# A change to a kernel

A Trainium2 kernel in raw Bass. Each change is traced through the code before it is run; then its result is given, and at the end why.

## The inputs

From the reference program:

~~~python
kernel_name = 'mk_decoder_postln_d1_seqx_r8_0e14db'
~~~

The reference program's inputs, by name, type and shape:

~~~text
x: float32 [32, 56, 128]
ctx_1024: float32 [32, 1500, 128]
L0_attn_w_attn: float32 [128, 384]
L0_attn_b_attn: float32 [384]
L0_attn_w_proj: float32 [128, 128]
L0_attn_b_proj: float32 [128]
L0_xattn_wq: float32 [128, 128]
L0_xattn_wk: float32 [128, 128]
L0_xattn_wv: float32 [128, 128]
L0_xattn_wo: float32 [128, 128]
L0_xattn_rel_bias: float32 [32, 16]
L0_ffn_w1_w: float32 [512, 128]
L0_ffn_w1_s: float32 [512]
L0_ffn_w2_w: float32 [512, 128]
L0_ffn_w2_s: float32 [512]
L0_ffn_h1_w: float32 [512, 512]
L0_ffn_h1_s: float32 [512]
L0_ffn_h2_w: float32 [512, 512]
L0_ffn_h2_s: float32 [512]
L0_ffn_w3_w: float32 [128, 512]
L0_ffn_w3_s: float32 [128]
~~~

## The kernel

This version passes the check below. Parts that the changes do not touch are left out, as marked.

~~~python
from contextlib import ExitStack
import numpy as np
import concourse.bass as bass
from concourse import mybir
F32 = mybir.dt.float32
BF16 = mybir.dt.bfloat16
ALU = mybir.AluOpType
ACT = mybir.ActivationFunctionType
AX = mybir.AxisListType
B, T, C, S = 32, 56, 128, 1500
H, DH = 16, 8
HID = 512
P = 128
EPS = 1e-5
TOK = B * T
GB = 8
NG = B // GB
GT = GB * T
TT = 2 * T
NTG = GT // TT
PAIRS = H // 2
SLOTS = 6
KRUNS = (3, 2, 1)
QPART = (0, 0, 0, 1, 1, 2)
ROWS = 2 * SLOTS * DH
C_ROW = ROWS
M_ROW = ROWS + 3
AUG = ROWS + 6
HT = H * T
HALF = HT // 2
ST = -(-S // P)
CH = 500
NCH = S // CH
RING = 3
BODY = 6
TRIPS = 4
NEAR = 146
URANGE = NEAR + T - 1
VG = 6
A_COLS, B_COLS = 3 * T, 2 * T
PIECES = 5
MASKED = -10000000000.0
LOWEST = -3.0e38
def st_rows(j):
# ... lines 45 to 136 stand in the diff
        smx, ssum, srec = sb("smx", [T, NG, GB]), sb("ssum", [T, NG, GB]), sb("srec", [T, NG, GB])
        stats, mv = sb("stats", [TT, NG, NTG, 6]), sb("mv", [TT, NG, NTG, 2])
# ... lines 139 to 144 stand in the diff
        s_s, s_sm, s_sub, s_e, s_p = (sem(n) for n in ("s", "sm", "sub", "e", "p"))
# ... lines 146 to 182 stand in the diff
                        pe.wait_ge(s_ke, g)
                        pe.wait_ge(s_ve, g)
                    xg = xt[:, g * GT:(g + 1) * GT]
                    nc.tensor.matmul(ps[:, 0, 0:GT], wqkv[:, 0:C], xg, start=True, stop=True).then_inc(s_q, 1)
                    nc.tensor.matmul(ps[:, 1, 0:GT], wqkv[:, C:2 * C], xg, start=True, stop=True).then_inc(s_k, 1)
                    for b in range(GB):
                        mm = nc.tensor.matmul(ps[0:T, 2 + b // 4, (b % 4) * C:(b % 4 + 1) * C],
                                              xt[:, g * GT + b * T:g * GT + (b + 1) * T], wqkv[:, 2 * C:3 * C],
                                              start=True, stop=True)
                    mm.then_inc(s_v, 1)
                if st == 1:
# ... lines 194 to 197 left out
                    for b in range(GB):
                        mm = nc.tensor.matmul(ps[0:T, 4, b * T:(b + 1) * T], qt[:, g, b * T:(b + 1) * T],
                                              kt[:, g, b * T:(b + 1) * T], start=True, stop=True)
                    mm.then_inc(s_s, 1)
                if st == 2:
# ... lines 203 to 208 stand in the diff
                if st == 3:
                    pe.wait_ge(s_pte, g + 1)
# ... lines 211 to 218 stand in the diff
                    pe.wait_ge(s_oe, g + 1)
                    if g:
                        pe.wait_ge(s_ye, g)
                    for i in range(NTG):
                        mm = nc.tensor.matmul(ps[0:TT, 7, i * C:(i + 1) * C], at[:, g, i * TT:(i + 1) * TT],
                                              wproj[:, :], start=True, stop=True)
                    mm.then_inc(s_y, 1)
                if st == 5:
# ... lines 227 to 230 left out
                    for i in range(NTG):
                        mm = nc.tensor.transpose(ps[:, 5, i * TT:(i + 1) * TT], m.x1[:, g * NTG + i, :],
                                                 m.ident[0:TT, 0:TT])
                    mm.then_inc(s_x1t, 1)
                if st == 6:
                    pe.wait_ge(s_x1e, g + 1)
                    pe.wait_ge(s_sm, NG)
                    if g:
                        pe.wait_ge(s_qr, g)
# ... lines 240 to 247 stand in the diff
                if st == 1:
                    act.wait_ge(s_sub, g + 1)
                    nc.scalar.activation(sc[:, g, :, :], sc[:, g, :, :], ACT.Exp).then_inc(s_e, 1)
                if st == 3:
                    act.wait_ge(s_o, g + 1)
                    nc.scalar.copy(at[:, g, :], ps[:, 6, 0:GT]).then_inc(s_oe, 1)
                if st == 4:
                    act.wait_ge(s_var, g + 1)
                    act.wait_ge(s_xb, 1)
                    nc.scalar.activation(sd[:, g, :], mv[:, g, :, 1], ACT.Sqrt, bias=eps[:, 0:1]).then_inc(s_sd, 1)
                if st == 5:
                    act.wait_ge(s_x1t, g + 1)
                    nc.scalar.copy(x1t[:, g, :], ps[:, 5, 0:GT]).then_inc(s_x1e, 1)
                if st == 6:
                    act.wait_ge(s_qx, g + 1)
                    nc.scalar.copy(qpart[:, 0, g * GT:(g + 1) * GT], ps[:, 4, 0:GT]).then_inc(s_q1, 1)
        @block.vector
        def _(dve):
            count = [0]
            def link(ins):
# ... lines 268 to 282 stand in the diff
                    nc.vector.scalar_tensor_tensor(
                        out=scg, in0=ps[0:T, 4, 0:GT].rearrange("p (b s) -> p b s", b=GB), scalar=float(C) ** -0.5,
                        in1=mask[:, :].unsqueeze(1).broadcast_to([T, GB, T]), op0=ALU.mult, op1=ALU.add).then_inc(s_sm, 1)
                    dve.wait_ge(s_sm, g + 1)
                    link(nc.vector.tensor_reduce(smx[:, g, :], scg, AX.X, ALU.max))
                    nc.vector.tensor_tensor(scg, scg, bc(smx), ALU.subtract).then_inc(s_sub, 1)
                if st == 2:
                    dve.wait_ge(s_e, g + 1)
                    link(nc.vector.tensor_reduce(ssum[:, g, :], scg, AX.X, ALU.add))
# ... lines 292 to 294 left out
                    nc.vector.tensor_copy(pt[:, g, :], ps[0:T, 5, 0:GT]).then_inc(s_pte, 1)
                if st == 4:
                    dve.wait_ge(s_y, g + 1)
                    dve.wait_ge(s_xb, 2)
                    nc.vector.tensor_tensor(res[:, g, :, :].rearrange("p i c -> p (i c)"), ps[0:TT, 7, :],
                                            res[:, g, :, :].rearrange("p i c -> p (i c)"),
                                            ALU.add).then_inc(s_ye, 1)
# ... lines 302 to 321 left out
def cross_attention_block(nc, d, m):
    with ExitStack() as ctx:
        sem = lambda n: ctx.enter_context(nc.semaphore("ca_" + n))
        sb = lambda n, sh, dt=F32: ctx.enter_context(nc.sbuf_tensor(n, sh, dt))
        wk, wv = sb("wk", [C, C]), sb("wv", [C, C])
        sel = sb("sel", [P, 2, P])
        ctxt = sb("ctxt", [C, RING, S])
        k_left, kpart = sb("k_left", [C, S]), sb("kpart", [C, 3, S], BF16)
# ... lines 330 to 336 left out
        pv_ps = ctx.enter_context(nc.psum_tensor("pv_ps", [P, 512], F32))
        misc = ctx.enter_context(nc.psum_tensor("misc", [P, 512], F32))
        s_w = sem("w")
        s_ctx = [sem(f"ctx{r}") for r in range(RING)]
        s_kw, s_q = [sem(f"kw{i}") for i in range(3)], [sem(f"q{r}") for r in range(RING)]
        s_kl = [sem(f"kl{r}") for r in range(RING)]
        s_md = [sem(f"md{r}") for r in range(2)]
        s_mx, s_st, s_kp, s_vp, s_nt, s_pv, s_dn = (sem(n) for n in ("mx", "st", "kp", "vp", "nt", "pv", "dn"))
        s_k1, s_kf, s_k2, s_ve, s_ex, s_xr, s_nr, s_dr = (
            sem(n) for n in ("k1", "kf", "k2", "ve", "ex", "xr", "nr", "dr"))
        s_kr, s_k3, s_np = sem("kr"), sem("k3"), sem("np")
        s_mr, s_nb, s_nm, s_rc, s_xh = (sem(n) for n in ("mr", "nb", "nm", "rc", "xh"))
        block = ctx.enter_context(nc.Block())
        def batch(g, u):
            return BODY * g + u
        def run(iteration):
            def whole(eng):
                for b in range(FIRST, 2):
                    iteration(0, b)
                with eng.Fori(0, TRIPS) as g:
                    for k in range(BODY):
                        iteration(g, 2 + k)
                for b in range(2 + BODY * TRIPS, B + 1):
                    iteration(0, b)
# ... lines 361 to 372 stand in the diff
                4: ("v", 0, 1), 5: ("v", 1, 1), 6: ("nmt", 0, 1), 7: ("v", 2, 1)}
        NM, K2, REC_A, REC_B, XH = M0 - 1, 6, 4, 5, 7
        def max_items(g, u, j):
            for i in range(2):
                lag, n = (1, 2 * (j + ST - M0) + i) if j < M0 else (2, 2 * (j - M0) + i)
                if live(g, u + lag):
# ... lines 379 to 385 stand in the diff
                user = misc_user(g, uu, jj)
                if user:
# ... lines 388 to 394 stand in the diff
                        pe.wait_ge(s_dr if kind == "den" else s_nr, n + 1)
                    return
        @block.tensor
        def _(pe):
            pe.wait_ge(s_w, 16 * 4)
            def scores(g, u, j):
                if j == 0:
                    pe.wait_ge(s_md[u % 2], filled(g, u, 2, 48))
                wait(pe, s_ex, batch(g, u) * ST + j - 1)
# ... lines 404 to 410 stand in the diff
                lag, n, c, p = item
# ... lines 412 to 418 stand in the diff
                                 start=True, stop=True).then_inc(s_mx, 1)
            def values_a(g, u, j):
                n = batch(g, u)
                wait(pe, s_ex, n * ST + j + 1)
                if j == 0:
                    wait(pe, s_xr, n)
                    wait(pe, s_ve, 3 * n + 3)
                K = st_rows(j)
                for q in range(4):
                    nc.tensor.matmul(pv_ps[32 * q:32 * q + 32, 0:A_COLS],
                                     m.vals[0:K, u % 2, j, 32 * q:32 * q + 32],
                                     e_sb[0:K, j % RING, q * A_COLS:(q + 1) * A_COLS],
                                     start=(j == 0), stop=(j == ST - 1), skip_group_check=True)
            def values_b(g, u, j):
                K = st_rows(j)
                for i in range(2):
                    q = i + 2 * (j % 2)
                    off = 4 * A_COLS + i * B_COLS
                    mm = nc.tensor.matmul(pv_ps[32 * q:32 * q + 32, A_COLS:A_COLS + B_COLS],
# ... lines 438 to 440 left out
                mm.then_inc(s_pv, 1)
# ... lines 442 to 483 left out
        def _(dve):
            def iteration(g, u):
                b = batch(g, u)
                for j in range(ST):
                    if j < 2 and live(g, u):
                        dve.wait_ge(s_st, b * ST + j + 1)
                        if j == 0:
                            t, near = st_ps[:, 0, :, 0:HALF], m.near_t0[:, :].rearrange("p (a c) -> p a c", a=2)
                        else:
                            t = st_ps[0:NEAR - P, 1, :, 0:HALF].rearrange("p a (h t) -> p a h t", t=T)
                            t = t[:, :, :, T - NEAR + P:T]
                            near = m.near_t1[:, :].rearrange("p (a h t) -> p a h t", a=2, t=T)
                            near = near[:, :, :, T - NEAR + P:T]
                        nc.vector.tensor_tensor(t, t, near, ALU.add).then_inc(s_nb, 1)
                    for lag, n, c, p in max_items(g, u, j):
                        dve.wait_ge(s_mx, (b + lag) * CHUNKS + n + 1)
                        r = (u + lag) % 2
                        ins = nc.vector.tensor_reduce(cmax[:, r, c, p:p + 1],
                                                      max_ps[0:TT, n % 2, (NEAR if c == 0 else 0):CH],
                                                      AX.X, ALU.max)
                        if c == 0:
                            ins = nc.vector.tensor_tensor_reduce(
                                out=near_out[:, n % 2, :], in0=max_ps[0:TT, n % 2, 0:NEAR], in1=m.near_nat[:, p, :],
                                scale=1.0, scalar=LOWEST, op0=ALU.add, op1=ALU.max, accum_out=cmax[:, r, NCH, p:p + 1])
                        ins.then_inc(s_mr, 1)
                    if j == NM and live(g, u + 1):
                        dve.wait_ge(s_mr, (b + 2) * CHUNKS)
                        wait(dve, s_nt, b + 1)
                        nc.vector.tensor_reduce(nmax[:, :], cmax[:, (u + 1) % 2, :, :].rearrange("q c p -> q p c"),
                                                AX.X, ALU.max, negate=True).then_inc(s_nm, 1)
                    if live(g, u - 1):
                        if j == REC_A:
                            dve.wait_ge(s_dr, b)
                            nc.vector.reciprocal(rec[:, 0:A_COLS], den[:, 0:A_COLS]).then_inc(s_rc, 1)
                        if j == REC_B:
                            nc.vector.reciprocal(rec[:, A_COLS:A_COLS + B_COLS],
                                                 den[:, A_COLS:A_COLS + B_COLS]).then_inc(s_rc, 1)
                        if j == XH:
                            dve.wait_ge(s_rc, 2 * b)
                            nc.vector.tensor_tensor(m.xh[:, :, bass.ds((b - 1) * T, T)],
                                                    x_sb[:, :].rearrange("p (i t) -> p i t", i=PIECES),
                                                    rec[:, :].rearrange("p (i t) -> p i t", i=PIECES),
                                                    ALU.mult).then_inc(s_xh, 1)
            run(iteration)(dve)
        @block.scalar
        def _(act):
            def v_copy(n, u, c):
                act.wait_ge(s_vp, 3 * n + c + 1)
                src = misc[:, :].rearrange("p (i n) -> p i n", i=4)
                dst = m.vals[:, u % 2, 4 * c:4 * c + 4, :]
                parts = ((P, 0, 4),) if c < 2 else ((P, 0, 3), (st_rows(ST - 1), 3, 4))
# ... lines 535 to 540 left out
                ins.then_inc(s_ve, 1)
            def iteration(g, u):
                b = batch(g, u)
                for j in range(ST):
                    if live(g, u):
# ... lines 546 to 549 left out
                        wait(act, s_pv, w - RING + 1)
                        K = st_rows(j)
                        nc.scalar.activation(e_sb[0:K, j % RING, :].rearrange("p (a c) -> p a c", a=2),
                                             st_ps[0:K, j % 2, :, 0:HALF], ACT.Exp).then_inc(s_ex, 1)
                    if j == 1 and live(g, u - 1):
                        act.wait_ge(s_pv, b * ST)
                        wait(act, s_xh, b - 1)
                        nc.scalar.copy(x_sb[:, :], pv_ps[:, 0:PIECES * T]).then_inc(s_xr, 1)
                    user = misc_user(g, u, j)
                    if user:
# ... lines 560 to 569 stand in the diff
                        if kind == "v":
                            v_copy(n, u + lag, part)
                        if kind == "den":
                            act.wait_ge(s_dn, n + 1)
                            nc.scalar.copy(den[:, :], misc[:, 0:PIECES * T]).then_inc(s_dr, 1)
                        if kind == "nmt":
                            act.wait_ge(s_nt, n + 1)
                            if live(g, u):
# ... lines 578 to 601 stand in the diff
                    nc.gpsimd.tensor_tensor(nm_left[:, :], nm_left[:, :], nmp[:, 0, :],
                                            ALU.subtract).then_inc(s_np, 1)
                    pool.wait_ge(s_np, done + 2)
# ... lines 605 to 621 stand in the diff
                for a in range(2):
                    sp.dma_start(m.qst[a * SLOTS * DH:(a + 1) * SLOTS * DH, u % RING, :, a * T:(a + 1) * T],
                                 d["qslots"][a, :, :, bass.ds(n * T, T)].rearrange(
# ... lines 625 to 671 stand in the diff
    KC = HID // P
    with ExitStack() as ctx:
        sem = lambda n: ctx.enter_context(nc.semaphore("ff_" + n))
        sb = lambda n, sh, dt=F32: ctx.enter_context(nc.sbuf_tensor(n, sh, dt))
        wo = sb("wo", [P, PIECES, C])
        w1, w2, w3 = sb("w1", [C, HID]), sb("w2", [C, HID]), sb("w3", [P, KC, C])
        h1, h2 = sb("h1", [P, KC, HID]), sb("h2", [P, KC, HID])
        scales, s3 = sb("scales", [P, 4, KC]), sb("s3", [TT, C])
        res, x2 = sb("f_res", [TT, NG, NTG, C]), sb("x2", [TT, NG, NTG, C])
        stats, mv = sb("f_stats", [TT, NG, NTG, 6]), sb("f_mv", [TT, NG, NTG, 2])
        sd, rstd, eps = sb("f_sd", [TT, NG, NTG]), sb("f_rstd", [TT, NG, NTG]), sb("f_eps", [TT, 1])
        x2t = sb("x2t", [C, NG, GT])
        gate, ha, hb = sb("gate", [P, 2, GT]), sb("ha", [P, KC, NG, GT]), sb("hb", [P, KC, NG, GT])
        y3, out = sb("y3", [TT, 2, NTG, C]), sb("out_sb", [TT, NG, NTG, C])
        ps = ctx.enter_context(nc.psum_tensor("ff_ps", [P, 8, 512], F32))
        s_ld, s_y, s_ye, s_var, s_sd, s_x2, s_t, s_te = (sem(n) for n in ("ld", "y", "ye", "var", "sd", "x2", "t", "te"))
        s_mm, s_g, s_u, s_h1, s_h2, s_y3, s_y3e = (sem(n) for n in ("mm", "g", "u", "h1", "h2", "y3", "y3e"))
        s_out, s_o, s_ch, s_eps = (sem(n) for n in ("out", "o", "ch", "eps"))
        block = ctx.enter_context(nc.Block())
        NLD = 16 * 11
# ... lines 692 to 704 left out
        def _(sp):
            sp.dma_start(wo[:, :, :], d["wo"]).then_inc(s_ld, 16)
            for dst, src in ((w1, "w1"), (w2, "w2")):
                sp.dma_start(dst[:, :], d[src]).then_inc(s_ld, 16)
            for dst, src in ((w3, "w3"), (h1, "h1"), (h2, "h2")):
                sp.dma_start(dst[:, :, :], d[src].rearrange("(k p) n -> p k n", p=P)).then_inc(s_ld, 16)
            for i in range(4):
                sp.dma_start(scales[:, i, :], d["scales"][i]).then_inc(s_ld, 16)
            sp.dma_start(s3[:, :], d["s3"].broadcast_to([TT, C])).then_inc(s_ld, 16)
            for g in range(NG):
                sp.wait_ge(s_o, g + 1)
                sp.dma_start(d["out"][g * GT:(g + 1) * GT, :].rearrange("(i p) c -> p i c", p=TT),
                             out[:, g, :, :]).then_inc(s_out, 16)
            sp.wait_ge(s_out, 16 * NG)
        @block.gpsimd
        def _(pool):
            nc.gpsimd.memset(eps[:, :], EPS).then_inc(s_eps, 1)
# ... lines 722 to 776 left out
        def _(act):
            act.wait_ge(s_ld, NLD)
            act.wait_ge(s_eps, 1)
            def deviation(g, last=0):
                act.wait_ge(s_var, last + g + 1)
                nc.scalar.activation(sd[:, g, :], mv[:, g, :, 1], ACT.Sqrt, bias=eps[:, 0:1]).then_inc(s_sd, 1)
            def transposed(g):
                act.wait_ge(s_t, g + 1)
                nc.scalar.copy(x2t[:, g, :], ps[:, 1, 0:GT]).then_inc(s_te, 1)
            deviation(0)
            transposed(0)
            for g in range(NG):
                if g + 1 < NG:
                    deviation(g + 1)
                for o in range(KC):
                    n = number["in", g, o, 0]
                    act.wait_ge(s_mm, n + 1)
                    if g * KC + o >= 2:
                        act.wait_ge(s_u, g * KC + o - 1)
                    nc.scalar.activation(gate[:, o % 2, :], ps[:, bank(n), 0:GT], ACT.Silu,
                                         scale=scales[:, 0, o:o + 1]).then_inc(s_g, 1)
                if g + 1 < NG:
                    transposed(g + 1)
            for kind, row, dst, s in (("h1", 2, hb, s_h1), ("h2", 3, ha, s_h2)):
                for g in range(NG):
                    for o in range(KC):
                        n = number[kind, g, o, 0]
                        act.wait_ge(s_mm, n + 1)
                        nc.scalar.activation(dst[:, o, g, :], ps[:, bank(n), 0:GT], ACT.Gelu,
                                             scale=scales[:, row, o:o + 1]).then_inc(s, 1)
            for g in range(NG):
                deviation(g, NG)
        @block.vector
        def _(dve):
# ... lines 811 to 828 left out
            def first(g):
                dve.wait_ge(s_y, g + 1)
                nc.vector.tensor_tensor(res[:, g, :, :].rearrange("p i c -> p (i c)"), ps[0:TT, 0, :],
                                        m.x1[:, g * NTG:(g + 1) * NTG, :].rearrange("p i c -> p (i c)"),
                                        ALU.add).then_inc(s_ye, 1)
                dve.wait_ge(s_ye, g + 1)
                norm(g, x2, s_x2)
            dve.wait_ge(s_ld, NLD)
            first(0)
            for g in range(NG):
                if g + 1 < NG:
                    first(g + 1)
                for o in range(KC):
# ... lines 842 to 844 left out
                    nc.vector.scalar_tensor_tensor(out=ha[:, o, g, :], in0=ps[:, bank(n), 0:GT],
                                                   scalar=scales[:, 1, o:o + 1], in1=gate[:, o % 2, :],
                                                   op0=ALU.mult, op1=ALU.mult).then_inc(s_u, 1)
            for g in range(NG):
                dve.wait_ge(s_y3, g + 1)
                nc.vector.tensor_tensor(y3[:, g % 2, :, :], ps[0:TT, g % 2, :].rearrange("p (i c) -> p i c", i=NTG),
                                        s3[:, :].unsqueeze(1).broadcast_to([TT, NTG, C]), ALU.mult).then_inc(s_y3e, 1)
                dve.wait_ge(s_y3e, g + 1)
                link(nc.vector.tensor_tensor(res[:, g, :, :], y3[:, g % 2, :, :], x2[:, g, :, :], ALU.add))
                norm(g, out, s_o, NG)
def build(nc, d):
    with ExitStack() as ctx:
        sb = lambda n, sh, dt=F32: ctx.enter_context(nc.sbuf_tensor(n, sh, dt))
        m = Shared()
        m.ident = sb("ident_sb", [P, P])
        m.x1 = sb("x1", [TT, NG * NTG, C])
        m.xh = sb("xh", [P, PIECES, TOK])
        with ExitStack() as inner:
            ib = lambda n, sh, dt=F32: inner.enter_context(nc.sbuf_tensor(n, sh, dt))
            m.near_nat = ib("near_nat", [TT, PAIRS, NEAR])
# ... lines 865 to 871 stand in the diff
def _bucket_start():
    return [1, 2, 3, 4, 5, 6, 7, 8, 12, 16, 23, 32, 46, 64, 91]
def _onehot():
    starts = _bucket_start()
    out = np.zeros((32, URANGE), np.float32)
    for u in range(URANGE):
# ... lines 878 to 899 left out
def kernel(x, ctx_1024, L0_attn_w_attn, L0_attn_b_attn, L0_attn_w_proj, L0_attn_b_proj, L0_xattn_wq, L0_xattn_wk,
# ... lines 901 to 904 left out
    x, ctx = np.asarray(x), np.asarray(ctx_1024)
    flat = x.reshape(TOK, C)
# ... lines 907 to 928 left out
    d["skew"] = nc.dram_tensor("skew", (H, T, URANGE), F32, kind="Internal").ap()
    d["qslots"] = nc.dram_tensor("qslots", (2, SLOTS, C // 2, TOK), BF16, kind="Internal").ap()
    d["kparts"] = nc.dram_tensor("kparts", (RING, 2, 3, C // 2, S), BF16, kind="Internal").ap()
# ... lines 932 to 934 left out
~~~

## The check

Each version is built for the chip and then run in the instruction-level simulator with its race detector on. The run must end, and the outputs must be finite and agree with the reference within bounds. A version can fail by a data race, a semaphore race, a deadlock, NaN or inf, wrong values, a read of memory that it has not written, or a refusal by the build. The simulator fills memory that was never written with NaN and refuses most reads of bytes that still belong to an earlier tile. The race detector takes semaphore waits and drains, with what follows from them, as order. Queue order serves between TensorE's matmuls and transposes, except in the row-tile case below; on another engine it does not order a compute instruction's write after an earlier compute instruction's read, whatever the distance. It also counts as data races, when nothing orders them, two engines on one PSUM bank and 32-partition quadrant, reads included; two matmuls from different row tiles of one tiling mode into one bank and quadrant; and two Pool instructions in which different Q7 cores both read or both write the same 16 partitions, the cores being counted from each operand's start partition. A wait on an engine's compute instruction covers its earlier compute instructions. Most reads of SBUF or PSUM bytes last written under another tensor's name are refused, padding included.

## Change 1, to the kernel above

~~~diff
--- before.py
+++ after.py
@@ -45,92 +45,24 @@
     return min(P, S - j * P)
 class Shared:
     pass
-def setup_block(nc, d, m):
-    with ExitStack() as ctx:
-        sem = lambda n: ctx.enter_context(nc.semaphore(n))
-        rel = ctx.enter_context(nc.sbuf_tensor("rel", [32, H], F32))
-        onehot = ctx.enter_context(nc.sbuf_tensor("onehot", [32, URANGE], F32))
-        u_sb = ctx.enter_context(nc.sbuf_tensor("u_sb", [H, URANGE], F32))
-        far = ctx.enter_context(nc.sbuf_tensor("far", [1, H], F32))
-        c_row = ctx.enter_context(nc.sbuf_tensor("c_row", [1, HT], F32))
-        c_rest = ctx.enter_context(nc.sbuf_tensor("c_rest", [1, HT], F32))
-        c_parts = ctx.enter_context(nc.sbuf_tensor("c_parts", [1, 3, HT], BF16))
-        u_ps = ctx.enter_context(nc.psum_tensor("u_ps", [H, 512], F32))
-        t_ps = ctx.enter_context(nc.psum_tensor("t_ps", [P, 2, 512], F32))
-        s_load, s_c, s_cd = sem("su_load"), sem("su_c"), sem("su_cd")
-        s_mem, s_u, s_ue = sem("su_mem"), sem("su_u"), sem("su_ue")
-        s_ud, s_un, s_t, s_te, s_kz = sem("su_ud"), sem("su_un"), sem("su_t"), sem("su_te"), sem("su_kz")
-        s_cr = sem("su_cr")
-        block = ctx.enter_context(nc.Block())
-        @block.sync
-        def _(sp):
-            sp.dma_start(rel[:, :], d["rel_bias"]).then_inc(s_load, 16)
-            sp.dma_start(onehot[:, :], d["onehot"]).then_inc(s_load, 16)
-            sp.dma_start(m.ident[:, :], d["ident"]).then_inc(s_load, 16)
-            sp.dma_start(far[:, :], d["rel_bias"][31:32, :]).then_inc(s_c, 16)
-            sp.wait_ge(s_ue, 1)
-            sp.dma_start(d["skew"], u_sb[:, :].unsqueeze(1).broadcast_to([H, T, URANGE])).then_inc(s_ud, 16)
-            sp.wait_ge(s_ud, 16)
-            flat = d["skew"].rearrange("(p a) t u -> a p (t u)", a=2)
-            for a in range(2):
-                src = flat[a][:, T - 1:T - 1 + T * (URANGE - 1)].rearrange("p (t u) -> t p u", t=T)
-                sp.dma_start(m.near_nat[a * T:(a + 1) * T, :, :], src[:, :, 0:NEAR]).then_inc(s_un, 16)
-            sp.wait_ge(s_mem, 1)
-            sp.wait_ge(s_cd, 3)
-            for r in range(RING):
-                sp.dma_start(m.qst[C_ROW:C_ROW + 3, r, :, :].rearrange("i p c -> i (p c)"),
-                             c_parts[:, :, :]).then_inc(s_kz, 16)
-            sp.wait_ge(s_kz, 16 * RING)
-        @block.gpsimd
-        def _(pool):
-            areas = [(m.qst[:, :, :, :], 0.0)] + [(m.kst[ROWS:P, r, :, :], 0.0) for r in range(RING)]
-            areas += [(m.kst[ROWS:AUG, r, :, :], 1.0) for r in range(RING)]
-            areas += [(m.vals[:, r, :, :], 1.0) for r in range(2)]
-            for n, (area, value) in enumerate(areas):
-                if n:
-                    pool.wait_ge(s_mem, n)
-                nc.gpsimd.memset(area, value).then_inc(s_mem, 1)
-        @block.tensor
-        def _(pe):
-            pe.wait_ge(s_load, 48)
-            nc.tensor.matmul(u_ps[:, 0:URANGE], rel[:, :], onehot[:, :], start=True, stop=True).then_inc(s_u, 1)
-            pe.wait_ge(s_un, 32)
-            for p in range(PAIRS):
-                if p:
-                    pe.wait_ge(s_te, p)
-                nc.tensor.transpose(t_ps[:, 0, 0:TT], m.near_nat[:, p, 0:P], m.ident[0:TT, 0:TT])
-                nc.tensor.transpose(t_ps[0:NEAR - P, 1, 0:TT], m.near_nat[:, p, P:NEAR],
-                                    m.ident[0:TT, 0:TT]).then_inc(s_t, 1)
-        @block.vector
-        def _(dve):
-            dve.wait_ge(s_c, 16)
-            nc.vector.tensor_copy(c_row[:, :].rearrange("o (h t) -> o h t", h=H),
-                                  far[:, :].unsqueeze(2).broadcast_to([1, H, T])).then_inc(s_cr, 1)
-            dve.wait_ge(s_cr, 1)
-            nc.vector.tensor_copy(c_parts[:, 0, :], c_row[:, :]).then_inc(s_cd, 1)
-            dve.wait_ge(s_cd, 1)
-            nc.vector.tensor_tensor(c_rest[:, :], c_row[:, :], c_parts[:, 0, :], ALU.subtract).then_inc(s_cr, 1)
-            dve.wait_ge(s_cr, 2)
-            nc.vector.tensor_copy(c_parts[:, 1, :], c_rest[:, :]).then_inc(s_cd, 1)
-            dve.wait_ge(s_cd, 2)
-            nc.vector.tensor_tensor(c_parts[:, 2, :], c_rest[:, :], c_parts[:, 1, :], ALU.subtract).then_inc(s_cd, 1)
-            dve.wait_ge(s_u, 1)
-            nc.vector.tensor_copy(u_sb[:, :], u_ps[:, 0:URANGE]).then_inc(s_ue, 1)
-            for p in range(PAIRS):
-                dve.wait_ge(s_t, p + 1)
-                nc.vector.tensor_copy(m.near_t0[:, p * TT:(p + 1) * TT], t_ps[:, 0, 0:TT])
-                nc.vector.tensor_copy(m.near_t1[:, p * TT:(p + 1) * TT],
-                                      t_ps[0:NEAR - P, 1, 0:TT]).then_inc(s_te, 1)
+def stack_k(sp, d, m, u, signal):
+    r = u % RING
+    for a in range(2):
+        row = a * SLOTS * DH
+        for parts in KRUNS:
+            sp.dma_start(m.kst[row:row + parts * DH, r, :, :],
+                         d["kparts"][r, a, 0:parts, :, :].rearrange("i (e p) s -> (i e) p s", e=DH)).then_inc(signal, 16)
+            row += parts * DH
 def self_attention_block(nc, d, m):
     with ExitStack() as ctx:
         sem = lambda n: ctx.enter_context(nc.semaphore("sa_" + n))
         sb = lambda n, sh, dt=F32: ctx.enter_context(nc.sbuf_tensor(n, sh, dt))
         xt = m.xh[:, 0, :]
         qt, kt, x1t, qrest = (m.xh[:, i, :].rearrange("p (g n) -> p g n", g=NG) for i in (1, 2, 3, 4))
-        res = sb("res", [TT, NG, NTG, C])
+        res = m.x1[:, :, :].rearrange("p (g i) c -> p g i c", g=NG)
         wqkv, wproj, wq = sb("wqkv", [C, 3 * C]), sb("wproj", [C, C]), sb("wq", [C, C])
         bqk, bv, bproj, mask = sb("bqk", [C, 2]), sb("bv", [T, C]), sb("bproj", [TT, C]), sb("mask", [T, T])
-        v = sb("v", [T, NG, GB, C])
+        v = sb("v", [T, 2, GB, C])
         sc = sb("sc", [T, NG, GB, T])
         at = sb("at", [C, NG, GT])
         pt = at[0:T, :, :]
@@ -139,6 +71,13 @@
         sd, rstd = sb("sd", [TT, NG, NTG]), sb("rstd", [TT, NG, NTG])
         qpart = sb("qpart", [C, 3, TOK], BF16)
         eps = sb("eps", [TT, 1])
+        rel, onehot, u_sb = sb("rel", [32, H]), sb("onehot", [32, URANGE]), sb("u_sb", [H, URANGE])
+        far, far_left = sb("far", [1, H]), sb("far_left", [1, H])
+        far_part, c_parts = sb("far_part", [1, 3, H], BF16), sb("c_parts", [1, 3, HT], BF16)
+        ones = sb("ones", [AUG - ROWS, S], BF16)
+        flat = m.vals[:, :, :, :].rearrange("p a b c -> p (a b c)")
+        ctxt, k_left = [flat[:, i * S:(i + 1) * S] for i in range(2)], flat[:, 2 * S:3 * S]
+        wk, kpart = sb("wk0", [C, C]), sb("kpart0", [C, 3, S], BF16)
         ps = ctx.enter_context(nc.psum_tensor("sa_ps", [P, 8, 512], F32))
         s_ld, s_xn = sem("ld"), sem("xn")
         s_q, s_k, s_v, s_qe, s_ke, s_ve = (sem(n) for n in ("q", "k", "v", "qe", "ke", "ve"))
@@ -146,37 +85,111 @@
         s_pt, s_pte, s_o, s_oe, s_y, s_ye = (sem(n) for n in ("pt", "pte", "o", "oe", "y", "ye"))
         s_var, s_sd, s_x1, s_x1t, s_x1e = (sem(n) for n in ("var", "sd", "x1", "x1t", "x1e"))
         s_qx, s_q1, s_qr, s_q3, s_out, s_ch, s_xb = (sem(n) for n in ("qx", "q1", "qr", "q3", "out", "ch", "xb"))
+        s_ur, s_u, s_ue, s_ud, s_un, s_nt, s_nte = (sem(n) for n in ("ur", "u", "ue", "ud", "un", "nt", "nte"))
+        s_far, s_fp, s_fd, s_kz, s_mem, s_id = (sem(n) for n in ("far", "fp", "fd", "kz", "mem", "id"))
+        s_cx, s_wk, s_kp, s_kf, s_kr, s_kw, s_kl = (sem(n) for n in ("cx", "wk", "kp", "kf", "kr", "kw", "kl"))
         block = ctx.enter_context(nc.Block())
+        K_AT, K_BANK = {(0, 0): 0, (2, 0): 1, (3, 2): 2}, (6, 6, 2)
+        NEAR_AT = {(3, 3): 0, (3, 4): 1}
         tau_stages = [(tau - st, st) for tau in range(NG + 6) for st in range(7) if 0 <= tau - st < NG]
-        NLD = 16 * 8
+        NLD = 16 * 9
         @block.sync
         def _(sp):
+            sp.dma_start(rel[:, :], d["rel_bias"]).then_inc(s_ur, 16)
+            sp.dma_start(onehot[:, :], d["onehot"]).then_inc(s_ur, 16)
+            sp.dma_start(wk[:, :], d["wk"]).then_inc(s_wk, 16)
+            sp.dma_start(ctxt[0], d["ctxT"][0:C, :]).then_inc(s_cx, 16)
             for dst, src in ((wqkv, d["w_attn"]), (bqk, d["b_qk"]), (wproj, d["w_proj"]),
                              (wq, d["wq"]), (mask, d["mask"])):
                 sp.dma_start(dst[:, :], src).then_inc(s_ld, 16)
             sp.dma_start(xt, d["xT"]).then_inc(s_ld, 16)
             sp.dma_start(bv[:, :], d["b_v"].broadcast_to([T, C])).then_inc(s_ld, 16)
             sp.dma_start(bproj[:, :], d["b_proj"].broadcast_to([TT, C])).then_inc(s_ld, 16)
-            sp.dma_start(res[:, :, :, :].rearrange("p g i c -> p (g i) c"),
-                         d["x"].rearrange("(i p) c -> p i c", p=TT)).then_inc(s_xn, 16)
+            sp.dma_start(m.ident[:, :], d["ident"]).then_inc(s_ld, 16)
+            sp.dma_start(m.x1[:, :, :], d["x"].rearrange("(i p) c -> p i c", p=TT)).then_inc(s_xn, 16)
+            sp.dma_start(far[:, :], d["rel_bias"][31:32, :]).then_inc(s_far, 16)
+            sp.wait_ge(s_ue, 1)
+            sp.dma_start(d["skew"], u_sb[:, :].unsqueeze(1).broadcast_to([H, T, URANGE])).then_inc(s_ud, 16)
+            sp.dma_start(ctxt[1], d["ctxT"][C:2 * C, :]).then_inc(s_cx, 16)
+            sp.wait_ge(s_mem, 2)
+            sp.dma_start(m.kst[ROWS:AUG, :, :, :].rearrange("k r p s -> k (r p) s"),
+                         ones[:, :].unsqueeze(1).broadcast_to([AUG - ROWS, RING * PAIRS, S])).then_inc(s_kz, 16)
+            sp.wait_ge(s_fd, 4)
+            for r in range(RING):
+                sp.dma_start(m.qst[C_ROW:C_ROW + 3, r, :, :].rearrange("i p c -> i (p c)"),
+                             c_parts[:, :, :]).then_inc(s_kz, 16)
+            sp.wait_ge(s_ud, 16)
+            skewed = d["skew"].rearrange("(p a) t u -> a p (t u)", a=2)
+            for a in range(2):
+                src = skewed[a][:, T - 1:T - 1 + T * (URANGE - 1)].rearrange("p (t u) -> t p u", t=T)
+                sp.dma_start(m.near_nat[a * T:(a + 1) * T, :, :], src[:, :, 0:NEAR]).then_inc(s_un, 16)
+            for n in range(RING):
+                sp.wait_ge(s_kr, 3 * n + 3)
+                if n == 0:
+                    sp.dma_start(ctxt[0], d["ctxT"][2 * C:3 * C, :]).then_inc(s_cx, 16)
+                for i in range(3):
+                    sp.dma_start(d["kparts"][n, :, i, :, :], kpart[:, i, :]).then_inc(s_kw, 16)
+                sp.wait_ge(s_kw, 48 * (n + 1))
+                stack_k(sp, d, m, n, s_kl)
             for g in range(NG):
                 sp.wait_ge(s_q3, g + 1)
                 for slot, i in enumerate(QPART):
                     sp.dma_start(d["qslots"][:, slot, :, g * GT:(g + 1) * GT],
                                  qpart[:, i, g * GT:(g + 1) * GT]).then_inc(s_out, 16)
             sp.wait_ge(s_out, 16 * SLOTS * NG)
+            sp.wait_ge(s_kz, 16 * (1 + RING))
+            sp.wait_ge(s_kl, 96 * RING)
         @block.gpsimd
         def _(pool):
+            nc.gpsimd.memset(m.qst[:, :, :, :], 0.0).then_inc(s_mem, 1)
+            nc.gpsimd.memset(ones[:, :], 1.0).then_inc(s_mem, 1)
             nc.gpsimd.memset(eps[:, :], EPS).then_inc(s_xb, 1)
-            pool.wait_ge(s_ld, NLD)
-            pool.wait_ge(s_xn, 16)
-            xb = res[:, :, :, :].rearrange("p g i c -> p (g i) c")
-            nc.gpsimd.tensor_tensor(xb, xb, bproj[:, :].unsqueeze(1).broadcast_to([TT, NG * NTG, C]),
-                                    ALU.add).then_inc(s_xb, 1)
+            for n in range(RING):
+                pool.wait_ge(s_kf, 3 * n + 3)
+                nc.gpsimd.tensor_tensor(kpart[:, 1, :], k_left, kpart[:, 0, :], ALU.subtract).then_inc(s_kr, 1)
+                pool.wait_ge(s_kr, 3 * n + 1)
+                nc.gpsimd.tensor_tensor(k_left, k_left, kpart[:, 0, :], ALU.subtract).then_inc(s_kr, 1)
+                pool.wait_ge(s_kr, 3 * n + 2)
+                nc.gpsimd.tensor_tensor(kpart[:, 2, :], k_left, kpart[:, 1, :], ALU.subtract).then_inc(s_kr, 1)
+                if n == 0:
+                    pool.wait_ge(s_ld, NLD)
+                    pool.wait_ge(s_xn, 16)
+                    nc.gpsimd.tensor_tensor(m.x1[:, :, :], m.x1[:, :, :],
+                                            bproj[:, :].unsqueeze(1).broadcast_to([TT, NG * NTG, C]),
+                                            ALU.add).then_inc(s_xb, 1)
+                    pool.wait_ge(s_xb, 2)
+            pool.wait_ge(s_kr, 3 * RING)
+            nc.gpsimd.memset(m.vals[:, :, :, :], 1.0).then_inc(s_mem, 1)
         @block.tensor
         def _(pe):
-            pe.wait_ge(s_ld, NLD)
+            pe.wait_ge(s_ur, 32)
+            nc.tensor.matmul(ps[0:H, 5, 0:URANGE], rel[:, :], onehot[:, :], start=True, stop=True).then_inc(s_u, 1)
+            pe.wait_ge(s_wk, 16)
             for g, st in tau_stages:
+                if (g, st) in K_AT:
+                    n = K_AT[g, st]
+                    pe.wait_ge(s_cx, 16 * (n + 1))
+                    if K_BANK[n] == 2:
+                        pe.wait_ge(s_ve, NG)
+                    for c in range(NCH):
+                        if 3 * n + c >= 2:
+                            pe.wait_ge(s_kf, 3 * n + c - 1)
+                        nc.tensor.matmul(ps[:, K_BANK[n] + c % 2, 0:CH], wk[:, :], ctxt[n % 2][:, c * CH:(c + 1) * CH],
+                                         start=True, stop=True).then_inc(s_kp, 1)
+                if (g, st) == (0, 0):
+                    pe.wait_ge(s_ld, NLD)
+                if (g, st) in NEAR_AT:
+                    i = NEAR_AT[g, st]
+                    pe.wait_ge(s_un, 32)
+                    pe.wait_ge(s_kf, 3 * RING)
+                    if i:
+                        pe.wait_ge(s_nte, 2 * i)
+                    for p in range(4):
+                        cols = slice(p * TT, (p + 1) * TT)
+                        nc.tensor.transpose(ps[:, 2, cols], m.near_nat[:, 4 * i + p, 0:P], m.ident[0:TT, 0:TT])
+                        mm = nc.tensor.transpose(ps[0:NEAR - P, 3, cols], m.near_nat[:, 4 * i + p, P:NEAR],
+                                                 m.ident[0:TT, 0:TT])
+                    mm.then_inc(s_nt, 1)
                 if st == 0:
                     if g:
                         pe.wait_ge(s_qe, g)
@@ -203,6 +216,8 @@
                     pe.wait_ge(s_p, g + 1)
                     if g:
                         pe.wait_ge(s_pte, g)
+                    else:
+                        pe.wait_ge(s_ue, 1)
                     for b in range(GB):
                         mm = nc.tensor.transpose(ps[0:T, 5, b * T:(b + 1) * T], sc[:, g, b, :], m.ident[0:T, 0:T])
                     mm.then_inc(s_pt, 1)
@@ -211,8 +226,10 @@
                     pe.wait_ge(s_ve, g + 1)
                     if g:
                         pe.wait_ge(s_oe, g)
+                    else:
+                        pe.wait_ge(s_kf, 6)
                     for b in range(GB):
-                        mm = nc.tensor.matmul(ps[:, 6, b * T:(b + 1) * T], v[:, g, b, :],
+                        mm = nc.tensor.matmul(ps[:, 6, b * T:(b + 1) * T], v[:, g % 2, b, :],
                                               pt[:, g, b * T:(b + 1) * T], start=True, stop=True)
                     mm.then_inc(s_o, 1)
                 if st == 4:
@@ -240,8 +257,19 @@
                     nc.tensor.matmul(ps[:, 4, 0:GT], wq[:, :], x1t[:, g, :], start=True, stop=True).then_inc(s_qx, 1)
         @block.scalar
         def _(act):
-            act.wait_ge(s_ld, NLD)
             for g, st in tau_stages:
+                if (g, st) in K_AT:
+                    n = K_AT[g, st]
+                    if n:
+                        act.wait_ge(s_kw, 48 * n)
+                        act.wait_ge(s_kr, 3 * n)
+                    for c in range(NCH):
+                        act.wait_ge(s_kp, 3 * n + c + 1)
+                        cols, src = slice(c * CH, (c + 1) * CH), ps[:, K_BANK[n] + c % 2, 0:CH]
+                        nc.scalar.copy(kpart[:, 0, cols], src)
+                        nc.scalar.copy(k_left[:, cols], src).then_inc(s_kf, 1)
+                if (g, st) == (0, 0):
+                    act.wait_ge(s_ld, NLD)
                 if st == 0:
                     act.wait_ge(s_q, g + 1)
                     nc.scalar.activation(qt[:, g, :], ps[:, 0, 0:GT], ACT.Identity, bias=bqk[:, 0:1]).then_inc(s_qe, 1)
@@ -268,15 +296,39 @@
                 count[0] += 1
                 ins.then_inc(s_ch, 1)
                 dve.wait_ge(s_ch, count[0])
+            dve.wait_ge(s_u, 1)
+            nc.vector.tensor_copy(u_sb[:, :], ps[0:H, 5, 0:URANGE]).then_inc(s_ue, 1)
             dve.wait_ge(s_ld, NLD)
             for g, st in tau_stages:
+                if (g, st) == (0, 1):
+                    dve.wait_ge(s_far, 16)
+                    nc.vector.tensor_copy(far_part[:, 0, :], far[:, :]).then_inc(s_fp, 1)
+                    dve.wait_ge(s_fp, 1)
+                    nc.vector.tensor_tensor(far_left[:, :], far[:, :], far_part[:, 0, :], ALU.subtract).then_inc(s_fp, 1)
+                    dve.wait_ge(s_fp, 2)
+                    nc.vector.tensor_copy(far_part[:, 1, :], far_left[:, :]).then_inc(s_fp, 1)
+                    dve.wait_ge(s_fp, 3)
+                    nc.vector.tensor_tensor(far_part[:, 2, :], far_left[:, :], far_part[:, 1, :],
+                                            ALU.subtract).then_inc(s_fd, 1)
+                    dve.wait_ge(s_fd, 1)
+                    for i in range(3):
+                        nc.vector.tensor_copy(c_parts[:, i, :].rearrange("o (h t) -> o h t", h=H),
+                                              far_part[:, i, :].unsqueeze(2).broadcast_to([1, H, T])).then_inc(s_fd, 1)
+                if (g, st) in NEAR_AT:
+                    i = NEAR_AT[g, st]
+                    cols = slice(i * 4 * TT, (i + 1) * 4 * TT)
+                    dve.wait_ge(s_nt, i + 1)
+                    nc.vector.tensor_copy(m.near_t0[:, cols], ps[:, 2, 0:4 * TT]).then_inc(s_nte, 1)
+                    nc.vector.tensor_copy(m.near_t1[:, cols], ps[0:NEAR - P, 3, 0:4 * TT]).then_inc(s_nte, 1)
                 scg = sc[:, g, :, :]
                 bc = lambda a: a[:, g, :].unsqueeze(2).broadcast_to([T, GB, T])
                 if st == 0:
                     dve.wait_ge(s_k, g + 1)
                     nc.vector.tensor_scalar(kt[:, g, :], ps[:, 1, 0:GT], bqk[:, 1:2], None, ALU.add).then_inc(s_ke, 1)
                     dve.wait_ge(s_v, g + 1)
-                    nc.vector.tensor_tensor(v[:, g, :, :], ps[0:T, 2:4, :].rearrange("p a (b c) -> p (a b) c", b=4),
+                    if g >= 2:
+                        dve.wait_ge(s_o, g - 1)
+                    nc.vector.tensor_tensor(v[:, g % 2, :, :], ps[0:T, 2:4, :].rearrange("p a (b c) -> p (a b) c", b=4),
                                             bv[:, :].unsqueeze(1).broadcast_to([T, GB, C]), ALU.add).then_inc(s_ve, 1)
                 if st == 1:
                     dve.wait_ge(s_s, g + 1)
@@ -361,12 +413,14 @@
             return whole
         def filled(g, n, ring, step):
             return BODY // ring * step * g + step * (n // ring + 1)
+        def later(g, n):
+            return not isinstance(g, int) or RING <= n < B
         def wait(eng, s, v):
             if not isinstance(v, int) or v > 0:
                 eng.wait_ge(s, v)
         def live(g, n):
             return not isinstance(g, int) or 0 <= n < B
-        FIRST = -3
+        FIRST = -2
         M0 = 6
         CHUNKS = PAIRS * NCH
         MISC = {0: ("k", 0, 3), 1: ("k", 1, 3), 2: ("k", 2, 3), 3: ("den", 0, -1),
@@ -379,7 +433,7 @@
                     yield lag, n, n // PAIRS, n % PAIRS
         def misc_user(g, u, j):
             user = MISC.get(j)
-            return user if user and live(g, u + user[2]) else None
+            return user if user and (later if user[0] == "k" else live)(g, u + user[2]) else None
         def misc_free(pe, g, u, j):
             for back in range(1, 4 * ST):
                 uu, jj = u + (j - back) // ST, (j - back) % ST
@@ -388,7 +442,7 @@
                     kind, part, lag = user
                     n = batch(g, uu + lag)
                     if kind == "k":
-                        pe.wait_ge(s_kf, 3 * n + part + 1)
+                        pe.wait_ge(s_kf, 3 * (n - RING) + part + 1)
                     elif kind == "v":
                         pe.wait_ge(s_ve, 3 * n + part + 1)
                     else:
@@ -404,7 +458,8 @@
                 K = st_rows(j)
                 for p in range(PAIRS):
                     mm = nc.tensor.matmul(st_ps[0:K, j % 2, p // 4, (p % 4) * TT:(p % 4 + 1) * TT],
-                                          m.kst[:, u % RING, p, j * P:j * P + K], m.qst[:, u % RING, p, :],
+                                          m.kst[0:AUG, u % RING, p, j * P:j * P + K],
+                                          m.qst[0:AUG, u % RING, p, :],
                                           start=True, stop=True)
                 mm.then_inc(s_st, 1)
             def max_chunk(g, u, item):
@@ -412,7 +467,8 @@
                 r = (u + lag) % RING
                 if n == 0:
                     pe.wait_ge(s_q[r], filled(g, u + lag, RING, 32))
-                    pe.wait_ge(s_kl[r], filled(g, u + lag, RING, 96))
+                    if later(g, u + lag):
+                        pe.wait_ge(s_kl[r], filled(g, u + lag - RING, RING, 96))
                 wait(pe, s_mr, batch(g, u + lag) * CHUNKS + n - 1)
                 nc.tensor.matmul(max_ps[0:TT, n % 2, 0:CH], m.qst[0:M_ROW, r, p, :],
                                  m.kst[0:M_ROW, r, p, c * CH:(c + 1) * CH],
@@ -560,10 +616,10 @@
                         kind, part, lag = user
                         n = batch(g, u + lag)
                         if kind == "k":
-                            act.wait_ge(s_kp, 3 * n + part + 1)
+                            act.wait_ge(s_kp, 3 * (n - RING) + part + 1)
                             if part == 0:
-                                wait(act, s_kw[0], 16 * n)
-                                wait(act, s_k3, n)
+                                wait(act, s_kw[0], 16 * (n - RING))
+                                wait(act, s_k3, n - RING)
                             cols = slice(part * CH, (part + 1) * CH)
                             nc.scalar.copy(kpart[:, 0, cols], misc[:, 0:CH]).then_inc(s_k1, 1)
                             nc.scalar.copy(k_left[:, cols], misc[:, 0:CH]).then_inc(s_kf, 1)
@@ -578,24 +634,24 @@
                                 act.wait_ge(s_md[u % 2], filled(g, u, 2, 48))
                             nc.scalar.copy(nmp[:, 0, :], misc[0:PAIRS, 0:TT])
                             nc.scalar.copy(nm_left[:, :], misc[0:PAIRS, 0:TT]).then_inc(s_nr, 1)
-                    if j == K2 and live(g, u + 3):
-                        act.wait_ge(s_kr, b + 4)
-                        wait(act, s_kw[1], 16 * (b + 3))
+                    if j == K2 and later(g, u + 3):
+                        act.wait_ge(s_kr, b + 1)
+                        wait(act, s_kw[1], 16 * b)
                         nc.scalar.copy(kpart[:, 1, :], k_left[:, :]).then_inc(s_k2, 1)
             run(iteration)(act)
         @block.gpsimd
         def _(pool):
             def iteration(g, u):
                 b = batch(g, u)
-                if live(g, u + 3):
-                    pool.wait_ge(s_kf, 3 * (b + 3) + 3)
+                if later(g, u + 3):
+                    pool.wait_ge(s_kf, 3 * (b + 1))
                     nc.gpsimd.tensor_tensor(k_left[:, :], k_left[:, :], kpart[:, 0, :],
                                             ALU.subtract).then_inc(s_kr, 1)
                 if live(g, u + 1):
                     done = 3 * (b + 1)
                     pool.wait_ge(s_nr, b + 2)
-                    if live(g, u + 3):
-                        pool.wait_ge(s_kr, b + 4)
+                    if later(g, u + 3):
+                        pool.wait_ge(s_kr, b + 1)
                     nc.gpsimd.tensor_tensor(nmp[:, 1, :], nm_left[:, :], nmp[:, 0, :],
                                             ALU.subtract).then_inc(s_np, 1)
                     pool.wait_ge(s_np, done + 1)
@@ -605,17 +661,15 @@
                     nc.gpsimd.tensor_tensor(nmp[:, 2, :], nm_left[:, :], nmp[:, 1, :],
                                             ALU.subtract).then_inc(s_np, 1)
                     pool.wait_ge(s_np, done + 3)
-                if live(g, u + 3):
-                    pool.wait_ge(s_k2, b + 4)
-                    wait(pool, s_kw[2], 16 * (b + 3))
+                if later(g, u + 3):
+                    pool.wait_ge(s_k2, b + 1)
+                    wait(pool, s_kw[2], 16 * b)
                     nc.gpsimd.tensor_tensor(kpart[:, 2, :], k_left[:, :], kpart[:, 1, :],
                                             ALU.subtract).then_inc(s_k3, 1)
-                    pool.wait_ge(s_k3, b + 4)
+                    pool.wait_ge(s_k3, b + 1)
             run(iteration)(pool)
         @block.sync
         def _(sp):
-            def value(v):
-                return v if isinstance(v, int) else sp.snap(sp.to_reg(v))
             def load_ctx(n, u):
                 sp.dma_start(ctxt[:, u % RING, :], d["ctxT"][bass.ds(n * C, C), :]).then_inc(s_ctx[u % RING], 16)
             def load_q(n, u):
@@ -625,47 +679,40 @@
                                      "i (e p) t -> (i e) p t", e=DH)).then_inc(s_q[u % RING], 16)
             def store_k(u, i):
                 sp.dma_start(d["kparts"][u % RING, :, i, :, :], kpart[:, i, :]).then_inc(s_kw[i], 16)
-            def load_k(u):
-                r = u % RING
-                for a in range(2):
-                    row = a * SLOTS * DH
-                    for parts in KRUNS:
-                        sp.dma_start(m.kst[row:row + parts * DH, r, :, :],
-                                     d["kparts"][r, a, 0:parts, :, :].rearrange(
-                                         "i (e p) s -> (i e) p s", e=DH)).then_inc(s_kl[r], 16)
-                        row += parts * DH
             def iteration(g, u):
                 b = batch(g, u)
                 if live(g, u + 2):
                     if live(g, u - 1):
                         sp.wait_ge(s_st, b * ST)
                     load_q(b + 2, u + 2)
+                if later(g, u + 2):
                     for i in range(3):
-                        sp.wait_ge(s_kw[i], 16 * (b + 3))
-                    load_k(u + 2)
-                if live(g, u + 3):
-                    sp.wait_ge(s_k1, 3 * (b + 4))
+                        sp.wait_ge(s_kw[i], 16 * b)
+                    stack_k(sp, d, m, u + 2, s_kl[(u + 2) % RING])
+                if later(g, u + 3):
+                    sp.wait_ge(s_k1, 3 * (b + 1))
                     store_k(u + 3, 0)
                 if live(g, u + 4):
                     if live(g, u + 1):
                         sp.wait_ge(s_vp, 3 * (b + 2))
                     load_ctx(b + 4, u + 4)
-                if live(g, u + 3):
-                    sp.wait_ge(s_k2, b + 4)
+                if later(g, u + 3):
+                    sp.wait_ge(s_k2, b + 1)
                     store_k(u + 3, 1)
                 if live(g, u + 1):
                     sp.wait_ge(s_np, 3 * (b + 2))
                     for i in range(3):
                         sp.dma_start(m.qst[M_ROW + i:M_ROW + i + 1, (u + 1) % RING, :, :],
                                      nmp[:, i, :]).then_inc(s_md[(u + 1) % 2], 16)
-                if live(g, u + 3):
-                    sp.wait_ge(s_k3, b + 4)
+                if later(g, u + 3):
+                    sp.wait_ge(s_k3, b + 1)
                     store_k(u + 3, 2)
             for dst, src in ((wk, d["wk"]), (wv, d["wv"])):
                 sp.dma_start(dst[:, :], src).then_inc(s_w, 16)
             for i in range(2):
                 sp.dma_start(sel[:, i, :], d["sel"][i]).then_inc(s_w, 16)
-            load_ctx(0, 0)
+            for n in range(2):
+                load_ctx(n, n)
             run(iteration)(sp)
             sp.wait_ge(s_xh, B)
 def ffn_block(nc, d, m):
@@ -865,7 +912,6 @@
             m.near_t0, m.near_t1 = ib("near_t0", [P, HT]), ib("near_t1", [NEAR - P, HT])
             m.kst, m.qst = ib("kst", [P, RING, PAIRS, S], BF16), ib("qst", [P, RING, PAIRS, TT], BF16)
             m.vals = ib("vals", [P, 2, ST, 32 * VG])
-            setup_block(nc, d, m)
             self_attention_block(nc, d, m)
             cross_attention_block(nc, d, m)
         ffn_block(nc, d, m)
~~~

### Trace

1. Diff in order.
- `setup_block` is removed and `stack_k` is added (DMAs from `kparts` to `kst`, six per call). `res` becomes a view of `m.x1`. `v` shrinks from `NG`=4 slots to 2.
- New SBUF: `rel`, `onehot`, `u_sb`, `far*`, `c_parts`, `ones`, `wk0`, `kpart0`. `ctxt` and `k_left` are views of `m.vals`. New semaphores include `s_cx`, `s_kf`, `s_kr`, `s_kw`, `s_kl`, `s_nt`, `s_nte`.
- SP gains loads, the skew round trip, K stores and `stack_k`. Pool gains the K splits and memsets.
- PE gains the `u` matmul (bank 5), K projections (banks 6, 7, then 2, 3) and near transposes (banks 2, 3). ACT gains K copies. DVE gains `far` parts, near copies and a wait on `s_o` before the `v` write.
- Cross-attention: K counts shift by `RING`, guarded by `later`. `FIRST` becomes -2. Score operands are cut to `0:AUG`.

2. Space, in bytes per partition.
- Shared: ident 512, x1 8192, xh 35840, near_nat 4672, near_t0 and near_t1 7168, kst 72000, qst 5376, vals 18432. Sum 152192.
- Self-attention: weights, biases and mask 3816; v 8192, sc 7168, at 7168; small statistics about 1030; qpart 10752; rel, onehot, u_sb and far tensors about 1900; c_parts 5376; ones 3000; wk0 512; kpart0 9000. Sum about 57900.
- Total about 210100, against about 208 KiB. It fits by nearly 3 KB. The `vals` views need 3*1500 = 4500 of 2*12*192 = 4608 floats, which also fits.

3. K projection banks. Do two users of bank 6 overlap?
- For n=0, chunks 0, 1, 2 use banks 6, 7, 6. For n=1, chunk 0 uses bank 6 with `pe.wait_ge(s_kf, 3 * n + c - 1)` = 2, which covers chunks 0 and 1 only, not chunk 2.
- PE has already passed (1,0) with `pe.wait_ge(s_qe, g)` = 1. That increment comes from ACT at (0,0), after ACT's three K copies. A wait on an engine's compute instruction covers its earlier compute instructions, so chunk 2 is evacuated.
- For n=2 the banks are 2, 3, 2. `pe.wait_ge(s_ve, NG)` frees them from V, and chunk 8 waits for `s_kf` 7. The near transposes wait for 9. Bank 6 at (0,3) waits for `s_kf` 6, and bank 5 at (0,2) for `s_ue`. No bank conflict here.

4. K part buffers. ACT rewrites `kpart[:, 0]` and `k_left` for n only after `s_kw` 48n and `s_kr` 3n. SP waits for 48(n+1) before the next trip's stores, so each 48 is unambiguous. The Pool chain waits on `s_kr` step by step. The third context load waits for `s_kr` 3, after every read of `ctxt[0]`. The `vals` memset follows `s_kr` 9. These hold.

5. `s_cx`. Can different loads meet one wait?
- SP issues the `ctxt[0]` load, then, after `sp.wait_ge(s_ue, 1)`, the `ctxt[1]` load, both on `s_cx`.
- `s_ue` depends on `s_ur` and the `u` matmul, not on `ctxt[0]` having landed. PE's `pe.wait_ge(s_cx, 16 * (n + 1))` with n=0 wants 16.
- The Trainium skill's DMA page says completion is not FIFO per issuing engine, and that two DMAs in flight sharing a semaphore can fill each other's count. Nothing printed orders the first completion before the second load, so this is a possible semaphore race.

6. The halved `v`. Who reads slot 0 before it is overwritten, and can the new wait be met? The DVE lines are `if g >= 2: dve.wait_ge(s_o, g - 1)`, then a write to `v[:, g % 2, ...]` with `.then_inc(s_ve, 1)`.
- `tau_stages` runs tau upward and, within it, st upward:
  - tau 0: (0,0)
  - tau 1: (1,0), (0,1)
  - tau 2: (2,0), (1,1), (0,2)
  - tau 3: (3,0), (2,1), (1,2), (0,3)
- DVE at (0,0) and (1,0) has no new wait, so `s_ve` reaches 2.
- DVE at (2,0) writes `kt` and raises `s_ke` to 3. It then waits for `s_v` 3, which PE supplies at (2,0), and next for `s_o` >= 1.
- `s_o` is raised only by PE's st 3, `mm.then_inc(s_o, 1)`, first at (0,3) in tau 3.

7. Can PE get to (0,3) while DVE is held at (2,0)?
- PE must first issue (3,0), which stands earlier in tau 3. With g=3 it executes `pe.wait_ge(s_ve, g)`, that is `s_ve` >= 3.
- The third `s_ve` increment is the very `v` write that DVE is holding back. DVE is in order and nothing else increments `s_ve`.
- So DVE (2,0) waits for PE (0,3), PE (0,3) stands behind PE (3,0), and PE (3,0) waits for DVE (2,0). The cycle is closed by printed lines.
- PE may stop even earlier: at (0,2), `pe.wait_ge(s_p, g + 1)` needs the softmax of group 0. DVE's own (0,2) reduction into `ssum` is queued after its (2,0). The line raising `s_p` is left out, but the cycle does not need it.
- In the old code `v` had four slots and DVE did not wait on `s_o` there, so the order was harmless. The slot is really needed: g=2 overwrites the `v` slot that (0,3) reads. The wait is right in value, but it lies across the pipeline order.

8. Could `s_o` be raised in time by anything else? PE's K_AT entries increment `s_kp`, and the near transposes increment `s_nt`. ACT only waits on `s_o`. No.

9. Remaining places.
- Near copies: `s_nte` reaches 2 before the second eight transposes, since i=1 waits for 2*i.
- SP's wait for `s_fd` 4 is met at DVE (0,1), in tau 1, before the stall.
- Cross-attention: with `later` from n=3, batch 3 has `3 * (n - RING)` = 0. `s_kf`, `s_k1`, `s_k2` and `s_k3` all drop by 3 batches together, and `s_kl` counts from 96 for u=3. For u+3=3, Pool waits for `s_kf` 3 and ACT for `s_kr` 1. They agree.
- `AUG` = 102 rows: rows 96 to 101 of `kst` are set by the `ones` DMA, and those of `qst` by the memset and later DMAs.

10. Weighing. The shared `s_cx` count is a race that is possible, and a detector may name it first. The cycle DVE (2,0) → PE (0,3) → PE (3,0) → DVE (2,0) occurs on every schedule and no output can be reached. The forecast is that the run stops with `s_o` at 0 and `s_ve` at 2.

Verdict before the run: it deadlocks (chance of passing: 2 in 100).

### Result

The version failed with a semaphore race.

~~~text
SemaphoreRace: SP (I-69) increments semaphore 144:sa_cx from 16 to 32 and is not ordered after PE (I-179)'s wait for it >= 16, which can be met by SP (I-55) (incremented it to 16) and also by this update: on hardware the wait may pass after either.
~~~

## Trying a fix

Step 5 found this: SP I-55 is the `ctxt[0]` load, I-69 the `ctxt[1]` load, and PE I-179 the n=0 wait for `sa_cx` >= 16. The third load endangers the n=1 wait likewise. Steps 6 and 7 also hold: `v` needs four slots in this stage order.

~~~diff
--- before.py
+++ after.py
@@ -63,5 +63,8 @@
         wqkv, wproj, wq = sb("wqkv", [C, 3 * C]), sb("wproj", [C, C]), sb("wq", [C, C])
         bqk, bv, bproj, mask = sb("bqk", [C, 2]), sb("bv", [T, C]), sb("bproj", [TT, C]), sb("mask", [T, T])
-        v = sb("v", [T, 2, GB, C])
+        v_low = sb("v", [T, 2, GB, C])
+        v_high = m.xh[0:T, 3:5, :].rearrange("p i n -> p (i n)")[:, 2 * TOK - 2 * GB * C:2 * TOK].rearrange(
+            "p (g b c) -> p g b c", g=2, b=GB)
+        v = [half[:, i, :, :] for half in (v_low, v_high) for i in range(2)]
         sc = sb("sc", [T, NG, GB, T])
         at = sb("at", [C, NG, GT])
@@ -111,4 +114,5 @@
             sp.wait_ge(s_ue, 1)
             sp.dma_start(d["skew"], u_sb[:, :].unsqueeze(1).broadcast_to([H, T, URANGE])).then_inc(s_ud, 16)
+            sp.wait_ge(s_cx, 16)
             sp.dma_start(ctxt[1], d["ctxT"][C:2 * C, :]).then_inc(s_cx, 16)
             sp.wait_ge(s_mem, 2)
@@ -127,4 +131,5 @@
                 sp.wait_ge(s_kr, 3 * n + 3)
                 if n == 0:
+                    sp.wait_ge(s_cx, 32)
                     sp.dma_start(ctxt[0], d["ctxT"][2 * C:3 * C, :]).then_inc(s_cx, 16)
                 for i in range(3):
@@ -230,5 +235,5 @@
                         pe.wait_ge(s_kf, 6)
                     for b in range(GB):
-                        mm = nc.tensor.matmul(ps[:, 6, b * T:(b + 1) * T], v[:, g % 2, b, :],
+                        mm = nc.tensor.matmul(ps[:, 6, b * T:(b + 1) * T], v[g][:, b, :],
                                               pt[:, g, b * T:(b + 1) * T], start=True, stop=True)
                     mm.then_inc(s_o, 1)
@@ -327,7 +332,5 @@
                     nc.vector.tensor_scalar(kt[:, g, :], ps[:, 1, 0:GT], bqk[:, 1:2], None, ALU.add).then_inc(s_ke, 1)
                     dve.wait_ge(s_v, g + 1)
-                    if g >= 2:
-                        dve.wait_ge(s_o, g - 1)
-                    nc.vector.tensor_tensor(v[:, g % 2, :, :], ps[0:T, 2:4, :].rearrange("p a (b c) -> p (a b) c", b=4),
+                    nc.vector.tensor_tensor(v[g], ps[0:T, 2:4, :].rearrange("p a (b c) -> p (a b) c", b=4),
                                             bv[:, :].unsqueeze(1).broadcast_to([T, GB, C]), ALU.add).then_inc(s_ve, 1)
                 if st == 1:
~~~

SP lands each context load before issuing the next, so both `s_cx` waits count the right loads. Groups 2 and 3 of `v` take the last 2048 floats of `xh` rows 3 and 4, adding no space; the closing `s_o` wait goes. `x1t` for g=3 is written after PE (3,5), and `qrest` likely only after PE (0,6), both behind PE (3,3). Remaining risk: left-out lines and cross-attention counts. Chance of passing: 77 in 100.

The patched version passed the check.

The pass confirms that the patched version runs to its end in the simulator, with right values and no race found; it was not run on a chip. It cures the race. SP now lets no two of the three context loads overlap. `v` keeps its halved tensor but borrows `m.xh` for groups 2 and 3. No run tested the `v` hunks alone. That `qrest` is written late enough was a guess at left-out lines.

## Why change 1 failed

The rule: an increment that a wait for at least a count does not need, but that can meet it in place of a counted one, must be ordered after that wait, or after the increments that it counted. The second load's had neither order. `s_ue` comes from the `u` matmul, which needs `rel` and `onehot` but not `ctxt[0]`. For the third load, `sp.wait_ge(s_kr, 3 * n + 3)` gives order only after PE's n=0 work, not after the wait at 32 (not run). Before the change self-attention loaded no context, and cross-attention's loads have one semaphore per slot, `s_ctx[u % RING]`.

For the stall the rule is that an engine executes its waits in program order, so a wait is never met when the work it needs stands behind another engine's wait for something that this engine does only later. Four slots of `v` had made that wait needless.

A chip could be harmed. The Trainium skill's DMA page says each DMA engine that takes part posts its own increment, and that two DMAs in flight on one semaphore can satisfy a wait before the first has landed, with stale data measured. PE could then project a partly loaded `ctxt[0]`.

The trace in hindsight. Step 5 found the fault exactly, but called it "a possible semaphore race". Step 10 then put the deadlock first because it "occurs on every schedule". The detector judges missing order, not unlucky timing, so on the printed lines the race is as certain as the cycle. It is also met earlier: SP issues the `ctxt[1]` load soon after `s_ue`, and PE's n=0 wait stands at (0,0), whereas the stall needs DVE at (2,0) and PE at (3,0) or before.

The cycle of steps 6 and 7 still follows from the printed lines, but no run reached it. The patched version removes `dve.wait_ge(s_o, g - 1)` and gives each group its own slot, so its pass shows neither that the cycle would have stalled nor that it would not.

To carry over. When increments from more than one source, such as two DMA loads, share a semaphore and a consumer waits for a partial count, look for an order from that wait, or from the increments it counts, to each increment that it does not count but that can meet it in place of a counted one; if none exists, rank the race as certain, and place it by when it is met relative to any later deadlock.
